# A change to a kernel

A Trainium2 kernel in raw Bass. Each change is traced through the code before it is run; then its result is given, and at the end why.

## The inputs

From the reference program:

~~~python
kernel_name = 'mk_early_fusion_d1_tok_img1024_r4_fcc297'
~~~

The reference program's inputs, by name, type and shape:

~~~text
x: float32 [32, 96, 96, 3]
txt: float32 [32, 77, 256]
L0_tok_W: float32 [256, 768]
L0_tok_b: float32 [256]
L0_attn_Wq: float32 [256, 256]
L0_attn_Wk: float32 [256, 256]
L0_attn_Wv: float32 [256, 256]
L0_attn_Wo: float32 [256, 256]
L0_ffn_phi_w: float32 [2048, 256]
L0_ffn_phi_b: float32 [2048]
L0_ffn_expert_w: float32 [64, 256, 256]
L0_ffn_expert_b: float32 [64, 256]
~~~

## The kernel

This version passes the check below. Parts that the changes do not touch are left out, as marked.

~~~python
import numpy as np
import concourse.bass as bass
from concourse import mybir
from contextlib import ExitStack
F32 = mybir.dt.float32
F32R = mybir.dt.float32r
ALU = mybir.AluOpType
ACT = mybir.ActivationFunctionType
AX_X = mybir.AxisListType.X
BATCH, PATCHES, WORDS, C = 32, 36, 77, 256
T = PATCHES + WORDS
TOKENS = BATCH * T
PDIM = 16 * 16 * 3
KP = PDIM // 128
KC = C // 128
HEADS, DH = 16, 16
EXPERTS, SLOTS = 64, 32
E = EXPERTS * SLOTS
EB = E // 128
# ... lines 20 to 25 left out
FULL_TILES = TOKENS // 128
TAIL = TOKENS - FULL_TILES * 128
TILES = FULL_TILES + 1
TG = 4
# ... lines 30 to 40 left out
def val(n):
    return n if isinstance(n, int) else n.k * n.per + n.rest
def head_of(g, j):
    return 8 * (g // 2) + 2 * j + g % 2
def embed(nc, patches, wt, bias_row, emb, loads):
    tiles = BATCH * PATCHES // 128
    with ExitStack() as ctx:
        sb = lambda name, shape, dt=F32: ctx.enter_context(nc.sbuf_tensor(f"embed_{name}", shape, dt))
        sem = lambda name: ctx.enter_context(nc.semaphore(f"embed_{name}"))
# ... lines 50 to 54 left out
        acc = [ctx.enter_context(nc.psum_tensor(f"embed_acc{i}", [128, C], F32)) for i in range(2)]
# ... lines 56 to 89 left out
        def _(pe):
            pe.wait_ge(w_in, 16)
            for t in range(tiles):
# ... lines 93 to 95 left out
                for k in range(KP):
                    last = nc.tensor.matmul(acc[t % 2][:], px[:, t % 2, k, :], wt_sb[:, k, :],
# ... lines 98 to 107 left out
def attend(nc, emb, txt, rope_cos, rope_sin, ident, wqk, wv, wo, h2):
    (wqk_hi, wqk_lo), (wv_hi, wv_lo), (wo_hi, wo_lo) = wqk, wv, wo
    with ExitStack() as ctx:
        sb = lambda name, shape, dt=F32: ctx.enter_context(nc.sbuf_tensor(f"attend_{name}", shape, dt))
        pb = lambda name, shape: ctx.enter_context(nc.psum_tensor(f"attend_{name}", shape, F32))
        sem = lambda name: ctx.enter_context(nc.semaphore(f"attend_{name}"))
# ... lines 114 to 120 left out
        xn = [sb(f"xn{i}", [T, C]) for i in range(2)]
        xt_hi = [sb(f"xt_hi{i}", [128, KC, T], F32R) for i in range(2)]
        xt_lo = [sb(f"xt_lo{i}", [128, KC, T], F32R) for i in range(2)]
# ... lines 124 to 138 left out
        p_turn = [pb(f"p_turn{i}", [128, 4, T]) for i in range(2)]
# ... lines 140 to 149 left out
        stats_ok, mv_ok, xn_ok = sem("stats_ok"), sem("mv_ok"), sem("xn_ok")
        var_ok, rstd_ok = sem("var_ok"), sem("rstd_ok")
        xt_ps_ok, xt_hi_ok, xt_lo_ok = sem("xt_ps_ok"), sem("xt_hi_ok"), sem("xt_lo_ok")
# ... lines 153 to 172 left out
        def _(sp):
            sp.dma_start(cos[:], rope_cos).then_inc(tables_in, 16)
            sp.dma_start(sin[:], rope_sin).then_inc(tables_in, 16)
            def load(dst, ld, b, par):
                sp.dma_start(dst[par][0:PATCHES, :], emb[bass.ds(val(b * PATCHES), PATCHES), :]).then_inc(ld[par], 16)
                sp.dma_start(dst[par][PATCHES:T, :], txt[bass.ds(val(b * WORDS), WORDS), :]).then_inc(ld[par], 16)
            for b in range(2):
                load(h_in, h_ld, b, b)
            def step(b, half, par, projects, turns, scores, finishes):
                if projects:
                    sp.wait_ge(xn_ok, val(b + 3))
                    if not isinstance(b, int) or b + 4 < BATCH:
                        load(h_in, h_ld, b + 4, par)
                if scores:
                    if not isinstance(b, int) or b >= 2:
                        sp.wait_ge(h2_ok, val(b - 1))
                    load(h_res, hr_ld, b, par)
                if finishes:
                    sp.wait_ge(h2_ok, val(b))
                    sp.dma_start(h2[bass.ds(val((b - 1) * T), T), :], h_out[1 - par][:]).then_inc(h2_out[1 - par], 16)
# ... lines 193 to 202 left out
        def _(dve):
# ... lines 204 to 225 left out
            def step(b, half, par, projects, turns, scores, finishes):
# ... lines 227 to 249 left out
                if projects:
# ... lines 251 to 256 left out
                    for e in range(2):
                        last = nc.vector.tensor_tensor(
# ... lines 259 to 286 left out
        def _(pool):
            pool.wait_ge(consts, 3)
            def step(b, half, par, projects, turns, scores, finishes):
                if projects:
                    pool.wait_ge(mv_ok, val(b + 3))
                    nc.gpsimd.tensor_tensor(mv[:, 1:2], mv[:, 1:2], eps[:], ALU.add).then_inc(var_ok, 1)
                    pool.wait_ge(var_ok, val(b + 3))
                    if not isinstance(b, int) or b >= -1:
                        pool.wait_ge(xn_ok, val(b + 2))
                    nc.gpsimd.tensor_tensor(rstd[:], mv[:, 1:2], power[:], ALU.pow).then_inc(rstd_ok, 1)
                    pool.wait_ge(rope_ok, val(b + 3))
                    if not isinstance(b, int) or b >= -1:
                        pool.wait_ge(hi_ok, val(2 * (b + 2)))
                    nc.gpsimd.tensor_tensor(turned[:], rope_a[:], rope_b[:], ALU.add).then_inc(turned_ok, 1)
                    for s, slot in ((0, 2), (1, 1)):
                        pool.wait_ge(hi_ok, val(2 * (b + 2) + s + 1))
                        nc.gpsimd.tensor_tensor(stack[par][:, s, :, slot * DH:(slot + 1) * DH].bitcast(F32R),
                                                turned[:, s * HEADS:(s + 1) * HEADS, :],
                                                stack[par][:, s, :, 0:DH], ALU.subtract).then_inc(lo_ok, 1)
# ... lines 306 to 308 left out
        def _(act):
            act.wait_ge(consts, 3)
            def exp_group(b, g):
                act.wait_ge(sub_ok, val(GROUPS * b + g + 1))
                nc.scalar.activation(prob[g % 2][:], prob[g % 2][:], ACT.Exp, scale=DH ** -0.5).then_inc(exp_ok, 1)
            def keep_prob_t(b, g):
# ... lines 315 to 317 left out
                nc.scalar.activation(prob_t[g % 2][:], p_turn[g % 2][0:T], ACT.Copy).then_inc(pt_ok, 1)
            def keep_qkt(b, par, n):
# ... lines 320 to 323 left out
                nc.scalar.activation(dst[:, 4 * (n % 2):4 * (n % 2) + 4, 0:T], p_turn[n % 2][:], ACT.Copy).then_inc(qkt_ok, 1)
            def step(b, half, par, projects, turns, scores, finishes):
# ... lines 326 to 328 left out
                if projects:
                    act.wait_ge(xt_ps_ok, val(b + 3))
                    if not isinstance(b, int) or b >= 0:
                        act.wait_ge(v_ps_ok, val(b + 1))
                    nc.scalar.activation(xt_hi[par][:], xt_ps, ACT.Copy).then_inc(xt_hi_ok, 1)
# ... lines 334 to 345 left out
                if turns:
# ... lines 347 to 351 left out
                    nc.scalar.activation(vp[1 - par][:, :, 0:DH], p_v[:, 0, :].rearrange("p (h d) -> p h d", d=DH),
                                         ACT.Copy).then_inc(v_ok, 1)
                if projects:
# ... lines 355 to 357 left out
                    for s, step_ in ((0, 1), (1, 2)):
                        dst = stack[par][:, s].rearrange("p h (r d) -> p h r d", d=DH)[:, :, 0:step_ + 1:step_, :]
                        src = turned[:, s * HEADS:(s + 1) * HEADS, :].unsqueeze(2).broadcast_to([T, HEADS, 2, DH])
                        nc.scalar.activation(dst.bitcast(F32R), src, ACT.Copy).then_inc(hi_ok, 1)
                if finishes:
# ... lines 363 to 365 left out
                    nc.scalar.activation(ont_hi[:], xt_ps, ACT.Copy).then_inc(ont_hi_ok, 1)
                if scores:
# ... lines 368 to 370 left out
                    nc.scalar.activation(ot_sb[:], p_ot[:], ACT.Copy).then_inc(ot_ok, 1)
            steps(act, step)
        @block.tensor
        def _(pe):
            pe.wait_ge(consts, 3)
            def score(b, par, g):
# ... lines 377 to 379 left out
                for j in range(GH):
                    h = head_of(g, j)
                    last = nc.tensor.matmul(p_score[g % 2][:, j, :], qt[par][base:base + 3 * DH, h // 2, 0:T],
                                            kt[par][base:base + 3 * DH, h // 2, :], start=True, stop=True)
                last.then_inc(score_ok, 1)
            def turn_probs(b, g):
                pe.wait_ge(exp_ok, val(GROUPS * b + g + 1))
                for j in range(GH):
                    last = nc.tensor.transpose(p_turn[g % 2][0:T, j, :], prob[g % 2][:, j, :], ident[0:T, 0:T])
                last.then_inc(pt_ps_ok, 1)
            def weigh_values(b, par, g):
                pe.wait_ge(pt_ok, val(GROUPS * b + g + 1))
                for j in range(GH):
                    last = nc.tensor.matmul(p_ot[32 * j:32 * j + 32, g, :], vp[par][:, head_of(g, j), :],
                                            prob_t[g % 2][:, j, :], start=True, stop=True)
                last.then_inc(pv_ok, 1)
            def turn_qk(b, par, n):
                for i in range(4):
                    hp = 4 * (n % 2) + i
                    last = nc.tensor.transpose(p_turn[n % 2][:, i, :],
                                               stack[1 - par][:, n // 2, 2 * hp:2 * hp + 2, :], ident[0:T, 0:T])
                last.then_inc(qkt_ps_ok, 1)
            def split_product(out, hi, lo, w_hi, w_lo):
                n = 0
                for a, w in ((hi, w_hi), (hi, w_lo), (lo, w_hi)):
                    for k in range(KC):
                        last = nc.tensor.matmul(out, a[:, k, :], w[:, k, :], start=n == 0, stop=n == 3 * KC - 1)
                        n += 1
                return last
            def step(b, half, par, projects, turns, scores, finishes):
# ... lines 410 to 414 left out
                if projects:
                    pe.wait_ge(xn_ok, val(b + 3))
                    if not first or b >= -1:
                        pe.wait_ge(xt_lo_ok, val(b + 2))
                    if not first or b >= 2:
                        pe.wait_ge(ont_lo_ok, val(b - 1))
                    for k in range(KC):
                        last = nc.tensor.transpose(xt_ps[:, k, :], xn[par][:, 128 * k:128 * k + 128], ident[0:T, 0:T])
                    last.then_inc(xt_ps_ok, 1)
# ... lines 424 to 429 left out
                if projects:
                    pe.wait_ge(xt_lo_ok, val(b + 3))
                    if not first or b >= -1:
                        pe.wait_ge(rope_ok, val(b + 2))
                    split_product(p_qk[:], xt_hi[par], xt_lo[par], wqk_hi, wqk_lo).then_inc(qk_ok, 1)
# ... lines 435 to 452 left out
                if turns:
# ... lines 454 to 463 left out
                    split_product(p_v[:, 0, :], xt_hi[1 - par], xt_lo[1 - par], wv_hi, wv_lo).then_inc(v_ps_ok, 1)
                if finishes:
                    pe.wait_ge(ot_ok, val(b))
                    if projects:
                        pe.wait_ge(xt_lo_ok, val(b + 3))
                    for g in range(GROUPS):
                        last = nc.tensor.transpose(p_misc[0:T, 128 * g:128 * g + 128], ot_sb[:, g, :], ident[:, :])
                    last.then_inc(o_ps_ok, 1)
                    pe.wait_ge(on_ok, val(b))
                    for k in range(KC):
                        last = nc.tensor.transpose(xt_ps[:, k, :], on[:].rearrange("p g j d -> p (g j d)")[:, 128 * k:128 * k + 128],
                                                   ident[0:T, 0:T])
                    last.then_inc(ont_ps_ok, 1)
# ... lines 477 to 481 left out
def dispatch(nc, h2, phi, slot_bias, ident, xacc, ct_out):
    phi_hi, phi_lo = phi
    bias_rows, bias_ones = slot_bias
    with ExitStack() as ctx:
        sb = lambda name, shape, dt=F32: ctx.enter_context(nc.sbuf_tensor(f"dispatch_{name}", shape, dt))
        pb = lambda name, shape: ctx.enter_context(nc.psum_tensor(f"dispatch_{name}", shape, F32))
        sem = lambda name: ctx.enter_context(nc.semaphore(f"dispatch_{name}"))
        RING = 2 * TG
        h_t = [sb(f"h_t{i}", [128, C]) for i in range(2)]
        xn = [sb(f"xn{i}", [128, C]) for i in range(2)]
        x = [sb(f"x{i}", [128, C]) for i in range(RING)]
        stats, mv, rstd, power = sb("stats", [128, 6]), sb("mv", [128, 2]), sb("rstd", [128, 1]), sb("power", [128, 1])
        eps = sb("eps", [128, 1])
        xt_hi, xt_lo = sb("xt_hi", [128, KC, 128], F32R), sb("xt_lo", [128, KC, 128], F32R)
        dmax, cmax = sb("dmax", [128, EXPERTS]), sb("cmax", [128, SLOTS])
        dsum, csum = sb("dsum", [128, 2, EXPERTS]), sb("csum", [128, 2, SLOTS])
        disp = [sb(f"disp{i}", [128, EXPERTS, SLOTS]) for i in range(RING)]
        comb = [sb(f"comb{i}", [128, EXPERTS, SLOTS]) for i in range(2)]
        ct = [sb(f"ct{i}", [128, EB, 128]) for i in range(2)]
        logits = pb("logits", [128, EXPERTS, SLOTS])
        p_turn = [pb(f"p_turn{i}", [128, 4, 128]) for i in range(2)]
        p_sum = [pb(f"p_sum{i}", [128, 2, C]) for i in range(2)]
        NB = 4
        XB = EXPERTS // NB
        bank = lambda c: slice(c * XB, (c + 1) * XB)
        consts = sem("consts")
        h_ld, ct_st = [sem("h_ld0"), sem("h_ld1")], [sem("ct_st0"), sem("ct_st1")]
        stats_ok, mv_ok, var_ok, rstd_ok, x_ok = sem("stats_ok"), sem("mv_ok"), sem("var_ok"), sem("rstd_ok"), sem("x_ok")
        xt_ps_ok, xt_hi_ok, xt_lo_ok = sem("xt_ps_ok"), sem("xt_hi_ok"), sem("xt_lo_ok")
        logit_ok, dmax_ok, dsub_ok, cmax_ok, csub_ok = sem("logit_ok"), sem("dmax_ok"), sem("dsub_ok"), sem("cmax_ok"), sem("csub_ok")
        dexp_ok, cexp_ok, dsum_ok, csum_ok = sem("dexp_ok"), sem("cexp_ok"), sem("dsum_ok"), sem("csum_ok")
        drec_ok, crec_ok, disp_ok, comb_ok = sem("drec_ok"), sem("crec_ok"), sem("disp_ok"), sem("comb_ok")
        kept_ok = sem("kept_ok")
        ct_ps_ok, ct_ok, sum_ok, acc_ok = sem("ct_ps_ok"), sem("ct_ok"), sem("sum_ok"), sem("acc_ok")
        block = ctx.enter_context(nc.Block())
        UNITS = EB // 2
# ... lines 518 to 524 stand in the diff
                    step(Count(k, RING, c), lambda n, c=c: Count(k, TG, (c + n) // 2), c, 128)
# ... lines 526 to 531 stand in the diff
            if not static(t):
                return [(2 * t - UNITS + i, PER * (c % TG) + i) for i in range(PER)]
            if t < TG:
                return []
            g = FULL_TILES // TG - 1 + t - FULL_TILES
            return [(UNITS * g + u, u) for u in range(UNITS)]
        @block.sync
        def _(sp):
            def load(t, par, rows=128):
                sp.dma_start(h_t[par][0:rows], h2[bass.ds(val(t * 128), rows), :]).then_inc(h_ld[par], 16)
            load(0, 0)
            load(1, 1)
            def store(t, par, rows):
                for q in range(4):
                    sp.wait_ge(ct_ok, val(4 * t + q + 1))
# ... lines 547 to 559 stand in the diff
            for t in range(-1, TG):
                step(t, None, t, 128)
            with sp.Fori(0, (FULL_TILES - 2 * TG) // TG) as k:
                for c in range(TG, 2 * TG):
                    step(Count(k, TG, c), None, c, 128)
            for t in range(FULL_TILES - TG, FULL_TILES + 2):
                step(t, None, t, 128)
            sp.wait_ge(ct_st[0], 64 * ((TILES + 1) // 2))
            sp.wait_ge(ct_st[1], 64 * (TILES // 2))
        @block.vector
        def _(dve):
            for i in range(2):
                nc.vector.memset(xacc[:, i * EB // 2:(i + 1) * EB // 2, :], 0.0).then_inc(acc_ok, 1)
            nc.vector.memset(eps[:], EPS)
            nc.vector.memset(power[:], -0.5).then_inc(consts, 1)
            dve.wait_ge(acc_ok, 2)
            def norm(n, par, xc, rows, half):
                dve.wait_ge(h_ld[par], val(16 * (half + 1)))
                nc.vector.bn_stats(stats[0:rows], h_t[par][0:rows]).then_inc(stats_ok, 1)
                dve.drain()
                nc.vector.bn_aggr(mv[0:rows], stats[0:rows]).then_inc(mv_ok, 1)
            def norm_end(n, par, xc, rows):
                dve.wait_ge(rstd_ok, val(n + 1))
                if not static(n) or n >= 2:
                    dve.wait_ge(kept_ok, val(n - 1))
                    dve.wait_ge(xt_ps_ok, val(n - 1))
                nc.vector.tensor_scalar(xn[xc % 2][0:rows], h_t[par][0:rows], mv[0:rows, 0:1], rstd[0:rows],
                                        ALU.subtract, ALU.mult).then_inc(x_ok, 1)
            def keep_sum(s, u):
                dve.wait_ge(sum_ok, val(s + 1))
# ... lines 590 to 608 stand in the diff
                        dve.wait_ge(ct_ps_ok, val(4 * (t - 1)))
                    for b in range(NB):
# ... lines 611 to 652 stand in the diff
                    d = disp[c % RING][0:rows]
                    nc.gpsimd.tensor_tensor(d, d, dsum[0:rows, 1].unsqueeze(2).broadcast_to([rows, EXPERTS, SLOTS]),
                                            ALU.mult).then_inc(disp_ok, 1)
                    pool.wait_ge(crec_ok, val(t + 1))
                    m = comb[c % 2][0:rows]
                    nc.gpsimd.tensor_tensor(m, m, csum[0:rows, 1].unsqueeze(1).broadcast_to([rows, EXPERTS, SLOTS]),
                                            ALU.mult).then_inc(comb_ok, 1)
            steps(pool, step)
# ... lines 661 to 753 stand in the diff
                        for n_th, d in enumerate(tiles):
                            last = nc.tensor.matmul(p_sum[u % 2][:, i, :],
# ... lines 756 to 761 stand in the diff
        sb = lambda name, shape, dt=F32: ctx.enter_context(nc.sbuf_tensor(f"experts_{name}", shape, dt))
        pb = lambda name, shape: ctx.enter_context(nc.psum_tensor(f"experts_{name}", shape, F32))
        sem = lambda name: ctx.enter_context(nc.semaphore(f"experts_{name}"))
        RING = 8
        w = [sb(f"w{i}", [128, EPB, KC, C]) for i in range(RING)]
        eb = sb("eb", [128, EB, C])
        stats, mv, rstd = sb("stats", [128, EB, 6]), sb("mv", [128, EB, 2]), sb("rstd", [128, EB])
        power = sb("power", [128, EB])
        xs = sb("xs", [128, EB, C])
        xst = [sb(f"xst{i}", [128, KC, 128]) for i in range(2)]
        y = sb("y", [128, 2, C])
        p_t = [pb(f"p_t{i}", [128, KC, 128]) for i in range(2)]
        p_y = [pb(f"p_y{i}", [128, C]) for i in range(2)]
        eb_in, w_in = sem("eb_in"), [sem(f"w_in{i}") for i in range(RING)]
        clip_ok, stats_ok, mv_ok, var_ok, rstd_ok = sem("clip_ok"), sem("stats_ok"), sem("mv_ok"), sem("var_ok"), sem("rstd_ok")
        consts, norm_ok, tanh_ok, t_ps_ok, t_ok = sem("consts"), sem("norm_ok"), sem("tanh_ok"), sem("t_ps_ok"), sem("t_ok")
        y_ps_ok, y_ok, hi_ok, lo_ok = sem("y_ps_ok"), sem("y_ok"), sem("hi_ok"), sem("lo_ok")
        block = ctx.enter_context(nc.Block())
        @block.sync
        def _(sp):
            for j in range(EPB):
                sp.dma_start(eb[SLOTS * j:SLOTS * (j + 1)], ebias[j:j + 1].broadcast_to([SLOTS, EB, C])).then_inc(eb_in, 16)
            for i in range(EB):
                if i >= RING:
                    sp.wait_ge(y_ps_ok, i - RING + 1)
                sp.dma_start(w[i % RING][:], wexp[i]).then_inc(w_in[i % RING], 16)
        @block.vector
        def _(dve):
            nc.vector.memset(power[:], -0.5).then_inc(consts, 1)
            nc.vector.tensor_scalar(xacc[:], xacc[:], CLIP_LO, CLIP_HI, ALU.max, ALU.min).then_inc(clip_ok, 1)
            dve.wait_ge(clip_ok, 1)
            for i in range(EB):
                nc.vector.bn_stats(stats[:, i], xacc[:, i]).then_inc(stats_ok, 1)
            dve.wait_ge(stats_ok, EB)
            for i in range(EB):
                nc.vector.bn_aggr(mv[:, i], stats[:, i]).then_inc(mv_ok, 1)
            dve.wait_ge(rstd_ok, 1)
            for i in range(EB):
                nc.vector.tensor_scalar(xs[:, i], xacc[:, i], mv[:, i, 0:1], rstd[:, i:i + 1], ALU.subtract,
# ... lines 801 to 808 left out
        def _(pool):
            pool.wait_ge(consts, 1)
            pool.wait_ge(mv_ok, EB)
            nc.gpsimd.tensor_scalar(mv[:, :, 1], mv[:, :, 1], EPS, None, ALU.add).then_inc(var_ok, 1)
            pool.wait_ge(var_ok, 1)
            nc.gpsimd.tensor_tensor(rstd[:], mv[:, :, 1], power[:], ALU.pow).then_inc(rstd_ok, 1)
            for i in range(EB):
                pool.wait_ge(hi_ok, i + 1)
                nc.gpsimd.tensor_tensor(y_lo[:, i], y[:, i % 2], y_hi[:, i].bitcast(F32), ALU.subtract).then_inc(lo_ok, 1)
            pool.wait_ge(lo_ok, EB)
        @block.scalar
        def _(act):
# ... lines 821 to 823 left out
            for i in range(EB + 1):
                if i < EB:
# ... lines 826 to 828 left out
                    nc.scalar.activation(xst[i % 2][:], p_t[i % 2][:], ACT.Copy).then_inc(t_ok, 1)
                if i >= 1:
                    act.wait_ge(y_ok, i)
                    nc.scalar.activation(y_hi[:, i - 1], y[:, (i - 1) % 2], ACT.Copy).then_inc(hi_ok, 1)
        @block.tensor
        def _(pe):
            for i in range(EB + 1):
                if i < EB:
# ... lines 837 to 839 left out
                    for k in range(KC):
                        last = nc.tensor.transpose(p_t[i % 2][:, k], xs[:, i, 128 * k:128 * k + 128], ident[:, :])
                    last.then_inc(t_ps_ok, 1)
                if i >= 1:
                    n = i - 1
                    pe.wait_ge(t_ok, val(n + 1))
                    pe.wait_ge(w_in[n % RING], val(16 * (n // RING + 1)))
                    if n >= 2:
                        pe.wait_ge(y_ok, val(n - 1))
                    for k in range(KC):
                        for j in range(EPB):
                            last = nc.tensor.matmul(p_y[n % 2][SLOTS * j:SLOTS * (j + 1), :],
                                                    xst[n % 2][:, k, SLOTS * j:SLOTS * (j + 1)],
                                                    w[n % RING][:, j, k, :], start=k == 0, stop=k == KC - 1)
                    last.then_inc(y_ps_ok, 1)
def combine(nc, ct_in, h2, y_hi, y_lo, out):
    with ExitStack() as ctx:
        sb = lambda name, shape, dt=F32: ctx.enter_context(nc.sbuf_tensor(f"combine_{name}", shape, dt))
        sem = lambda name: ctx.enter_context(nc.semaphore(f"combine_{name}"))
        RING = 4
        raw = [sb(f"raw{i}", [128, EB, 128]) for i in range(RING)]
        h_t = [sb(f"h_t{i}", [128, C]) for i in range(RING)]
# ... lines 862 to 864 left out
        p_o = [ctx.enter_context(nc.psum_tensor(f"combine_p_o{i}", [128, C], F32)) for i in range(2)]
        ld, h_ld, st = [sem(f"ld{i}") for i in range(RING)], [sem(f"h_ld{i}") for i in range(RING)], [sem("st0"), sem("st1")]
        hi_ok, lo_ok, mm_ok, o_ok = sem("hi_ok"), sem("lo_ok"), sem("mm_ok"), sem("o_ok")
        block = ctx.enter_context(nc.Block())
        static = lambda t: isinstance(t, int)
        def steps(eng, step):
            for t in range(RING):
                step(t, 0, t, 128)
            with eng.Fori(0, FULL_TILES // RING - 1) as k:
                for c in range(RING):
                    step(Count(k, RING, RING + c), Count(k, 1, 1), c, 128)
            step(FULL_TILES, FULL_TILES // RING, 0, TAIL)
        @block.sync
        def _(sp):
            def step(t, turn, c, rows):
                if not static(t) or t >= RING:
                    sp.wait_ge(lo_ok, val(t - RING + 1))
                sp.dma_start(raw[c][:, :, 0:rows], ct_in[bass.ds(val(t * 128), 128), :, 0:rows]).then_inc(ld[c], 16)
                if not static(t) or t >= RING:
                    sp.wait_ge(o_ok, val(t - RING + 1))
                sp.dma_start(h_t[c][0:rows], h2[bass.ds(val(t * 128), rows), :]).then_inc(h_ld[c], 16)
            steps(sp, step)
        @block.scalar
        def _(act):
            def step(t, turn, c, rows):
                act.wait_ge(ld[c], val(16 * (turn + 1)))
                if not static(t) or t >= 2:
                    act.wait_ge(mm_ok, val(t - 1))
                nc.scalar.activation(hi[c % 2][:, :, 0:rows], raw[c][:, :, 0:rows], ACT.Copy).then_inc(hi_ok, 1)
            steps(act, step)
        @block.vector
        def _(dve):
# ... lines 897 to 902 left out
            def step(t, turn, c, rows):
                dve.wait_ge(hi_ok, val(t + 1))
                if not static(t) or t >= 2:
                    dve.wait_ge(mm_ok, val(t - 1))
                nc.vector.tensor_tensor(lo[c % 2][:, :, 0:rows], raw[c][:, :, 0:rows], hi[c % 2][:, :, 0:rows].bitcast(F32),
                                        ALU.subtract).then_inc(lo_ok, 1)
                if not static(t) or t >= 1:
                    finish(t - 1, turn if c else turn - 1, (c - 1) % RING, 128)
            steps(dve, step)
            finish(FULL_TILES, FULL_TILES // RING, 0, TAIL)
        @block.gpsimd
        def _(pool):
            def step(t, turn, c, rows):
                pool.wait_ge(o_ok, val(t + 1))
                pool.dma_start(out[bass.ds(val(t * 128), rows), :], o[c % 2][0:rows]).then_inc(st[c % 2], 16)
            steps(pool, step)
            pool.wait_ge(st[0], 16 * ((TILES + 1) // 2))
            pool.wait_ge(st[1], 16 * (TILES // 2))
        @block.tensor
        def _(pe):
            def step(t, turn, c, rows):
                pe.wait_ge(lo_ok, val(t + 1))
                if not static(t) or t >= 2:
                    pe.wait_ge(o_ok, val(t - 1))
                n = 0
                for a, y in ((hi, y_hi), (hi, y_lo), (lo, y_hi)):
                    for e in range(EB):
                        last = nc.tensor.matmul(p_o[c % 2][0:rows], a[c % 2][:, e, 0:rows], y[:, e, :],
                                                start=n == 0, stop=n == 3 * EB - 1)
                        n += 1
                last.then_inc(mm_ok, 1)
            steps(pe, step)
def program(nc, patches, txt, wt, tok_b, wqk, wv, wo, phi, phi_b, wexp, ebias, rope_cos, rope_sin, identity, out):
    emb = nc.dram_tensor("emb", (BATCH * PATCHES, C), F32, kind="Internal").ap()
    h2 = nc.dram_tensor("h2", (TOKENS, C), F32, kind="Internal").ap()
    ct = nc.dram_tensor("combine_t", (TILES * 128, EB, 128), F32, kind="Internal").ap()
    def parts(ctx, name, shape):
        return [ctx.enter_context(nc.sbuf_tensor(f"{name}_{part}", shape, F32R)) for part in ("hi", "lo")]
    with nc.sbuf_tensor("ident", [128, 128], F32) as ident, nc.sbuf_tensor("xacc", [128, EB, C], F32) as xacc:
        with ExitStack() as slots:
            phi_parts = parts(slots, "phi", [128, KC, E])
            bias_rows = slots.enter_context(nc.sbuf_tensor("bias_rows", [64, E], F32R))
            bias_ones = slots.enter_context(nc.sbuf_tensor("bias_ones", [64, 128], F32R))
            load_constants(nc, identity, ident, phi_b, bias_rows, bias_ones)
            with ExitStack() as projections:
                wqk_parts = parts(projections, "wqk", [128, KC, 2 * C])
                wv_parts = parts(projections, "wv", [128, KC, C])
                wo_parts = parts(projections, "wo", [128, KC, C])
                embed(nc, patches, wt, tok_b, emb, [(wqk, *wqk_parts), (wv, *wv_parts), (wo, *wo_parts),
                                                    (phi, *phi_parts)])
                attend(nc, emb, txt, rope_cos, rope_sin, ident, wqk_parts, wv_parts, wo_parts, h2)
            dispatch(nc, h2, phi_parts, (bias_rows, bias_ones), ident, xacc, ct)
        with ExitStack() as outputs:
            y_parts = parts(outputs, "y", [128, EB, C])
            experts(nc, xacc, wexp, ebias, ident, *y_parts)
            combine(nc, ct, h2, *y_parts, out)
def load_constants(nc, identity, ident, phi_b, bias_rows, bias_ones):
    with (nc.sbuf_tensor("bias_raw", [64, E], F32) as raw, nc.semaphore("in_ok") as in_ok,
          nc.semaphore("hi_ok") as hi_ok, nc.semaphore("zero_ok") as zero_ok, nc.semaphore("lo_ok") as lo_ok,
          nc.sbuf_tensor("bias_hi", [64, E], F32R) as hi, nc.Block() as block):
        @block.sync
        def _(sp):
            sp.dma_start(ident[:], identity).then_inc(in_ok, 16)
            sp.dma_start(raw[:], phi_b.broadcast_to([64, E])).then_inc(in_ok, 16)
        @block.vector
        def _(dve):
            nc.vector.memset(bias_rows[:].bitcast(F32), 0.0)
            nc.vector.memset(bias_ones[:].bitcast(F32), 1.0).then_inc(zero_ok, 1)
# ... lines 971 to 1009 left out
~~~

## The check

Each version is built for the chip and then run in the instruction-level simulator with its race detector on. The run must end, and the outputs must be finite and agree with the reference within bounds. A version can fail by a data race, a semaphore race, a deadlock, NaN or inf, wrong values, a read of memory that it has not written, or a refusal by the build. The simulator fills memory that was never written with NaN and refuses most reads of bytes that still belong to an earlier tile.

## Change 1, to the kernel above

~~~diff
--- before.py
+++ after.py
@@ -518,7 +518,7 @@
         PER = UNITS // TG
         def steps(eng, step):
             straight = lambda t: step(t, lambda n: (t + n) // 2, t, TAIL if t == FULL_TILES else 128)
-            for t in range(-1, TG):
+            for t in range(-2, TG):
                 straight(t)
             with eng.Fori(0, (FULL_TILES - TG) // RING) as k:
                 for c in range(TG, TG + RING):
@@ -526,6 +526,10 @@
             straight(FULL_TILES)
             straight(FULL_TILES + 1)
         static = lambda t: isinstance(t, int)
+        def flags(t):
+            if not static(t):
+                return True, True, True, 128
+            return 0 <= t < TILES, 0 <= t + 1 < TILES, t + 2 < TILES, TAIL if t + 1 == FULL_TILES else 128
         def products_of(n, xc):
             return PER * (n - xc % TG) - UNITS
         def sums(t, c):
@@ -547,13 +551,12 @@
                     sp.dma_start(ct_out[bass.ds(val(t * 128), 128), 4 * q:4 * q + 4, 0:rows],
                                  ct[par][:, 4 * q:4 * q + 4, 0:rows]).then_inc(ct_st[par], 16)
             def step(t, half, c, rows):
-                if not static(t) or t + 3 < TILES:
-                    if static(t) and t < 0:
-                        sp.wait_ge(x_ok, 1)
-                        load(2, 0)
+                if not static(t) or t + 3 <= TILES:
+                    sp.wait_ge(x_ok, val(t + 2))
+                    if not static(t) or t + 3 < TILES:
+                        load(t + 3, (c + 3) % 2, TAIL if static(t) and t + 3 == FULL_TILES else 128)
                     else:
-                        sp.wait_ge(x_ok, val(t + 2))
-                        load(t + 3, (c + 3) % 2, TAIL if static(t) and t + 3 == FULL_TILES else 128)
+                        load(0, TILES % 2)
                 if not static(t) or t >= 1:
                     store(t - 1, (c + 1) % 2,
                           TAIL if static(t) and t - 1 == FULL_TILES else 128)
@@ -590,19 +593,26 @@
                 nc.vector.tensor_tensor(xacc[:, 2 * u:2 * u + 2, :], p_sum[u % 2][:], xacc[:, 2 * u:2 * u + 2, :],
                                         ALU.add).then_inc(acc_ok, 1)
             def step(t, half, c, rows):
-                live = not static(t) or 0 <= t < TILES
-                more = not static(t) or t + 1 < TILES
-                nrows = TAIL if static(t) and t + 1 == FULL_TILES else 128
+                live, nxt, ahead, nrows = flags(t)
+                def dispatch_in(b):
+                    dve.wait_ge(logit_ok, val(NB * t + b + 1))
+                    nc.vector.reduce_max(dmax[0:rows, bank(b)], logits[0:rows, bank(b), :], AX_X).then_inc(dmax_ok, 1)
+                    dve.wait_ge(dmax_ok, val(NB * t + b + 1))
+                    if b == 0 and (not static(t) or t >= RING):
+                        dve.wait_ge(acc_ok, val(products_of(t, c) + 2))
+                    nc.vector.tensor_tensor(disp[c % RING][0:rows, bank(b), :], logits[0:rows, bank(b), :],
+                                            dmax[0:rows, bank(b)].unsqueeze(2).broadcast_to([rows, XB, SLOTS]),
+                                            ALU.subtract).then_inc(dsub_ok, 1)
                 if live:
-                    for b in range(NB):
-                        dve.wait_ge(logit_ok, val(NB * t + b + 1))
-                        nc.vector.reduce_max(dmax[0:rows, bank(b)], logits[0:rows, bank(b), :], AX_X).then_inc(dmax_ok, 1)
-                        dve.wait_ge(dmax_ok, val(NB * t + b + 1))
-                        if b == 0 and (not static(t) or t >= RING):
-                            dve.wait_ge(acc_ok, val(products_of(t, c) + 2))
-                        nc.vector.tensor_tensor(disp[c % RING][0:rows, bank(b), :], logits[0:rows, bank(b), :],
-                                                dmax[0:rows, bank(b)].unsqueeze(2).broadcast_to([rows, XB, SLOTS]),
-                                                ALU.subtract).then_inc(dsub_ok, 1)
+                    dispatch_in(0)
+                    dispatch_in(1)
+                if nxt:
+                    dve.wait_ge(xt_hi_ok, val(t + 2))
+                    nc.vector.tensor_tensor(xt_lo[:, :, 0:nrows], p_turn[0][:, 0:KC, 0:nrows],
+                                            xt_hi[:, :, 0:nrows].bitcast(F32), ALU.subtract).then_inc(xt_lo_ok, 1)
+                if live:
+                    dispatch_in(2)
+                    dispatch_in(3)
                     nc.vector.reduce_max(cmax[0:rows], logits[0:rows].rearrange("p n s -> p s n"), AX_X).then_inc(cmax_ok, 1)
                     dve.wait_ge(cmax_ok, val(t + 1))
                     if not static(t) or t >= 2:
@@ -611,42 +621,38 @@
                         nc.vector.tensor_tensor(comb[c % 2][0:rows, bank(b), :], logits[0:rows, bank(b), :],
                                                 cmax[0:rows].unsqueeze(1).broadcast_to([rows, XB, SLOTS]),
                                                 ALU.subtract).then_inc(csub_ok, 1)
-                if more:
-                    norm(t + 1, (c + 1) % 2, c + 1, nrows, half(1))
+                if ahead:
+                    norm(t + 2, c % 2, c + 2, 128 if not static(t) or t + 2 < FULL_TILES else TAIL, half(2))
                 if live:
                     dve.wait_ge(dexp_ok, val(2 * (t + 1)))
                     if not static(t) or t >= 1:
                         dve.wait_ge(disp_ok, val(t))
                     nc.vector.reduce_sum(dsum[0:rows, 0], disp[c % RING][0:rows], AX_X).then_inc(dsum_ok, 1)
-                if more:
-                    norm_end(t + 1, (c + 1) % 2, c + 1, nrows)
+                if ahead:
+                    norm_end(t + 2, c % 2, c + 2, 128)
                 if live:
                     dve.wait_ge(dsum_ok, val(t + 1))
                     nc.vector.reciprocal(dsum[0:rows, 1], dsum[0:rows, 0]).then_inc(drec_ok, 1)
+                for s, u in sums(t, c):
+                    keep_sum(s, u)
+                if live:
                     dve.wait_ge(cexp_ok, val(2 * (t + 1)))
                     if not static(t) or t >= 1:
                         dve.wait_ge(comb_ok, val(t))
                     nc.vector.reduce_sum(csum[0:rows, 0], comb[c % 2][0:rows].rearrange("p n s -> p s n"), AX_X).then_inc(csum_ok, 1)
                     dve.wait_ge(csum_ok, val(t + 1))
                     nc.vector.reciprocal(csum[0:rows, 1], csum[0:rows, 0]).then_inc(crec_ok, 1)
-                if more:
-                    dve.wait_ge(xt_hi_ok, val(t + 2))
-                    nc.vector.tensor_tensor(xt_lo[:, :, 0:nrows], p_turn[0][:, 0:KC, 0:nrows],
-                                            xt_hi[:, :, 0:nrows].bitcast(F32), ALU.subtract).then_inc(xt_lo_ok, 1)
-                for s, u in sums(t, c):
-                    keep_sum(s, u)
             steps(dve, step)
         @block.gpsimd
         def _(pool):
             pool.wait_ge(consts, 1)
             def step(t, half, c, rows):
-                live = not static(t) or 0 <= t < TILES
-                more = not static(t) or t + 1 < TILES
-                nrows = TAIL if static(t) and t + 1 == FULL_TILES else 128
-                if more:
-                    pool.wait_ge(mv_ok, val(t + 2))
+                live, nxt, ahead, nrows = flags(t)
+                if ahead:
+                    nrows = TAIL if static(t) and t + 2 == FULL_TILES else 128
+                    pool.wait_ge(mv_ok, val(t + 3))
                     nc.gpsimd.tensor_tensor(mv[0:nrows, 1:2], mv[0:nrows, 1:2], eps[0:nrows], ALU.add).then_inc(var_ok, 1)
-                    pool.wait_ge(var_ok, val(t + 2))
+                    pool.wait_ge(var_ok, val(t + 3))
                     nc.gpsimd.tensor_tensor(rstd[0:nrows], mv[0:nrows, 1:2], power[0:nrows], ALU.pow).then_inc(rstd_ok, 1)
                 if live:
                     pool.wait_ge(drec_ok, val(t + 1))
@@ -661,93 +667,74 @@
         @block.scalar
         def _(act):
             def step(t, half, c, rows):
-                live = not static(t) or 0 <= t < TILES
-                more = not static(t) or t + 1 < TILES
-                nrows = TAIL if static(t) and t + 1 == FULL_TILES else 128
-                two = lambda i: slice(2 * i * XB, 2 * (i + 1) * XB)
-                if live:
-                    for i in range(2):
-                        act.wait_ge(dsub_ok, val(NB * t + 2 * i + 2))
-                        d = disp[c % RING][0:rows, two(i), :]
-                        nc.scalar.activation(d, d, ACT.Exp).then_inc(dexp_ok, 1)
-                    for i in range(2):
-                        act.wait_ge(csub_ok, val(NB * t + 2 * i + 2))
-                        m = comb[c % 2][0:rows, two(i), :]
-                        nc.scalar.activation(m, m, ACT.Exp).then_inc(cexp_ok, 1)
-                if not static(t) or t >= 1:
-                    prow = TAIL if static(t) and t - 1 == FULL_TILES else 128
-                    for q in range(4):
-                        act.wait_ge(ct_ps_ok, val(4 * (t - 1) + q + 1))
-                        if q == 0 and (not static(t) or t >= 3):
-                            act.wait_ge(ct_st[(c + 1) % 2], val(64 * half(-1)))
-                        nc.scalar.activation(ct[(c + 1) % 2][:, 4 * q:4 * q + 4, 0:prow], p_turn[q % 2][:, :, 0:prow],
-                                             ACT.Copy).then_inc(ct_ok, 1)
-                if more:
-                    act.wait_ge(xt_ps_ok, val(t + 2))
-                    if not static(t) or t >= 0:
-                        act.wait_ge(logit_ok, val(NB * (t + 1)))
-                    nc.scalar.activation(xt_hi[:, :, 0:nrows], p_turn[0][:, 0:KC, 0:nrows], ACT.Copy).then_inc(xt_hi_ok, 1)
+                live, nxt, ahead, nrows = flags(t)
+                prow = TAIL if static(t) and t - 1 == FULL_TILES else 128
+                def exp_half(buf, before, done, i):
+                    act.wait_ge(before, val(NB * t + 2 * i + 2))
+                    part = buf[0:rows, 2 * i * XB:2 * (i + 1) * XB, :]
+                    nc.scalar.activation(part, part, ACT.Exp).then_inc(done, 1)
+                def keep_quarter(q):
+                    act.wait_ge(ct_ps_ok, val(4 * (t - 1) + q + 1))
+                    if q == 0 and (not static(t) or t >= 3):
+                        act.wait_ge(ct_st[(c + 1) % 2], val(64 * half(-1)))
+                    nc.scalar.activation(ct[(c + 1) % 2][:, 4 * q:4 * q + 4, 0:prow], p_turn[q % 2][:, :, 0:prow],
+                                         ACT.Copy).then_inc(ct_ok, 1)
                 if live:
                     act.wait_ge(x_ok, val(t + 1))
                     if not static(t) or t >= RING:
                         act.wait_ge(acc_ok, val(products_of(t, c) + 2))
                     nc.scalar.activation(x[c % RING][0:rows], xn[c % 2][0:rows], ACT.Copy).then_inc(kept_ok, 1)
+                if nxt:
+                    act.wait_ge(xt_ps_ok, val(t + 2))
+                    nc.scalar.activation(xt_hi[:, :, 0:nrows], p_turn[0][:, 0:KC, 0:nrows], ACT.Copy).then_inc(xt_hi_ok, 1)
+                if live:
+                    exp_half(disp[c % RING], dsub_ok, dexp_ok, 0)
+                if not static(t) or t >= 1:
+                    keep_quarter(0)
+                    keep_quarter(1)
+                if live:
+                    exp_half(disp[c % RING], dsub_ok, dexp_ok, 1)
+                    exp_half(comb[c % 2], csub_ok, cexp_ok, 0)
+                if not static(t) or t >= 1:
+                    keep_quarter(2)
+                    keep_quarter(3)
+                if live:
+                    exp_half(comb[c % 2], csub_ok, cexp_ok, 1)
             steps(act, step)
         @block.tensor
         def _(pe):
-            def step(t, half, c, rows):
-                live = not static(t) or 0 <= t < TILES
-                more = not static(t) or t + 1 < TILES
-                nrows = TAIL if static(t) and t + 1 == FULL_TILES else 128
-                if live:
-                    pe.wait_ge(xt_lo_ok, val(t + 1))
-                    for b in range(NB):
-                        if not static(t) or t >= 1:
-                            pe.wait_ge(csub_ok, val(NB * (t - 1) + b + 1))
-                        out = logits[0:rows, bank(b), :]
-                        cols = slice(512 * b, 512 * (b + 1))
-                        nc.tensor.matmul(out, bias_ones[:, 0:rows], bias_rows[:, cols], start=True, stop=False)
-                        for i, (a, w) in enumerate(((xt_hi, phi_hi), (xt_hi, phi_lo), (xt_lo, phi_hi))):
-                            for k in range(KC):
-                                last = nc.tensor.matmul(out, a[:, k, 0:rows], w[:, k, cols], start=False,
-                                                        stop=i == 2 and k == KC - 1)
-                        last.then_inc(logit_ok, 1)
-                if not static(t) or t >= 1:
-                    prow = TAIL if static(t) and t - 1 == FULL_TILES else 128
+            def turn_x(t, c, nrows):
+                pe.wait_ge(x_ok, val(t + 2))
+                if not static(t) or t >= 2:
+                    pe.wait_ge(ct_ok, val(4 * (t - 2) + 3))
+                for k in range(KC):
+                    last = nc.tensor.transpose(p_turn[0][:, k, 0:nrows], xn[(c + 1) % 2][0:nrows, 128 * k:128 * k + 128],
+                                               ident[0:nrows, 0:nrows])
+                last.then_inc(xt_ps_ok, 1)
+            def turn_weights(t, c, q):
+                prow = TAIL if static(t) and t - 1 == FULL_TILES else 128
+                flat = comb[(c + 1) % 2][0:prow].rearrange("p n s -> p (n s)")
+                if q == 0:
                     pe.wait_ge(comb_ok, val(t))
-                    flat = comb[(c + 1) % 2][0:prow].rearrange("p n s -> p (n s)")
-                    for q in range(4):
-                        if q >= 2:
-                            pe.wait_ge(ct_ok, val(4 * (t - 1) + q - 1))
-                        elif q == 0 and (not static(t) or t < TILES):
-                            pe.wait_ge(xt_lo_ok, val(t + 1))
-                        elif q == 0:
-                            pe.wait_ge(ct_ok, val(4 * (t - 1)))
-                        if q == 1 and (not static(t) or t >= 2):
-                            pe.wait_ge(ct_ok, val(4 * (t - 1)))
-                        for i in range(4):
-                            e = 4 * q + i
-                            last = nc.tensor.transpose(p_turn[q % 2][:, i, 0:prow], flat[:, 128 * e:128 * e + 128],
-                                                       ident[0:prow, 0:prow])
-                        last.then_inc(ct_ps_ok, 1)
-                if more:
-                    pe.wait_ge(x_ok, val(t + 2))
-                    if not static(t) or t >= 1:
-                        pe.wait_ge(ct_ok, val(4 * (t - 1) + 3))
-                    for k in range(KC):
-                        last = nc.tensor.transpose(p_turn[0][:, k, 0:nrows], xn[(c + 1) % 2][0:nrows, 128 * k:128 * k + 128],
-                                                   ident[0:nrows, 0:nrows])
-                    last.then_inc(xt_ps_ok, 1)
+                    if not static(t) or t + 1 < TILES:
+                        pe.wait_ge(xt_lo_ok, val(t + 2))
+                if (q > 0 or static(t) and t + 1 >= TILES) and (not static(t) or 4 * (t - 1) + q - 1 > 0):
+                    pe.wait_ge(ct_ok, val(4 * (t - 1) + q - 1))
+                for i in range(4):
+                    e = 4 * q + i
+                    last = nc.tensor.transpose(p_turn[q % 2][:, i, 0:prow], flat[:, 128 * e:128 * e + 128],
+                                               ident[0:prow, 0:prow])
+                last.then_inc(ct_ps_ok, 1)
+            def multiply_group(t, c, units):
                 tail = static(t) and t == FULL_TILES + 1
-                for m, (s, u) in enumerate(sums(t, c)):
-                    if tail:
-                        tiles, n = [FULL_TILES % RING], TAIL
-                    else:
-                        g = (c // TG + 1) % 2
-                        tiles, n = range(TG * g, TG * g + TG), 128
-                    if m == 0:
-                        pe.wait_ge(disp_ok, val(FULL_TILES + 1 if tail else t - c % TG))
-                        pe.wait_ge(kept_ok, val(FULL_TILES + 1 if tail else t - c % TG))
+                if tail:
+                    tiles, n = [FULL_TILES % RING], TAIL
+                else:
+                    g = (c // TG + 1) % 2
+                    tiles, n = range(TG * g, TG * g + TG), 128
+                for s, u in units:
+                    pe.wait_ge(disp_ok, val(FULL_TILES + 1 if tail else t - c % TG))
+                    pe.wait_ge(kept_ok, val(FULL_TILES + 1 if tail else t - c % TG))
                     pe.wait_ge(acc_ok, val(s + 1))
                     for i in range(2):
                         e = 2 * u + i
@@ -756,6 +743,34 @@
                                                     disp[d][0:n].rearrange("p n s -> p (n s)")[:, 128 * e:128 * e + 128],
                                                     x[d][0:n], start=n_th == 0, stop=n_th == len(tiles) - 1)
                     last.then_inc(sum_ok, 1)
+            def multiply_logits(t, nrows):
+                pe.wait_ge(xt_lo_ok, val(t + 2))
+                for b in range(NB):
+                    if not static(t) or t >= 0:
+                        pe.wait_ge(csub_ok, val(NB * t + b + 1))
+                    out = logits[0:nrows, bank(b), :]
+                    cols = slice(512 * b, 512 * (b + 1))
+                    nc.tensor.matmul(out, bias_ones[:, 0:nrows], bias_rows[:, cols], start=True, stop=False)
+                    for i, (a, w) in enumerate(((xt_hi, phi_hi), (xt_hi, phi_lo), (xt_lo, phi_hi))):
+                        for k in range(KC):
+                            last = nc.tensor.matmul(out, a[:, k, 0:nrows], w[:, k, cols], start=False,
+                                                    stop=i == 2 and k == KC - 1)
+                    last.then_inc(logit_ok, 1)
+            def step(t, half, c, rows):
+                live, nxt, ahead, nrows = flags(t)
+                units = sums(t, c)
+                if nxt:
+                    turn_x(t, c, nrows)
+                multiply_group(t, c, units[:1])
+                if not static(t) or t >= 1:
+                    turn_weights(t, c, 0)
+                    turn_weights(t, c, 1)
+                multiply_group(t, c, units[1:])
+                if not static(t) or t >= 1:
+                    turn_weights(t, c, 2)
+                    turn_weights(t, c, 3)
+                if nxt:
+                    multiply_logits(t, nrows)
             steps(pe, step)
 def experts(nc, xacc, wexp, ebias, ident, y_hi, y_lo):
     with ExitStack() as ctx:
~~~

### Trace

**Step 1. Hunks in order.**
- `steps`: starts at t=-2 on the engines that use it. The sync engine has its own loop.
- `flags(t)`: `live`, `nxt` (tile t+1), `ahead` (tile t+2), `nrows`.
- Sync: waits `x_ok` t+2, loads t+3 into `h_t[(c+3)%2]`, plus one dummy `load(0, TILES % 2)`.
- DVE: `xt_lo` moves between dispatch banks 1 and 2; norm runs two tiles ahead; `keep_sum` moves before the `csum` part.
- Pool: `mv`/`rstd` for t+2, semaphore counts t+3.
- ACT: keep of `x` and `xt_hi` first, exps interleaved with quarters; the `logit_ok` wait is gone.
- PE: `turn_x`, one product, quarters 0-1, other products, quarters 2-3, then logits of t+1.

Constants: TOKENS=3616, FULL_TILES=28, TAIL=32, TILES=29, RING=8, NB=4, UNITS=8, PER=2. Static t is -2..3, 28, 29; the loop covers 4..27.

**Step 2. Loads and the dummy.** Sync at t=-1 waits `x_ok`≥1 and loads tile 2 into `h_t[0]`. At t=10 it waits 12 (tile 11 normalised) and loads 13 into `h_t[1]`. At t=25 it loads tile 28, 32 rows, into slot 0. At t=26, t+3=29 equals TILES: wait 28, then load tile 0 into `h_t[1]`. Who consumes it? At t=27 `flags` returns `ahead` True, so DVE runs `norm` for 29, waiting `h_ld[1]` ≥ 16*(14+1)=240. Loads to parity 1 are tiles 1,3,..,27, which is 14, plus the dummy, 15: 240. Without the dummy this would hang; with it the count is exact. Each load follows consumption of the previous one on its semaphore, so increments do not mix. Tile 28 is normalised with 128 rows; rows 32..127 of `h_t[0]` hold tile 26, written and finite.

**Step 3. Prologue.** t=-2: only `ahead`, norm 0, `half(2)`=0, slot 0. Pool waits `mv_ok` 1, DVE waits `rstd_ok` 1, `x_ok` becomes 1. t=-1: PE `turn_x` waits `x_ok` 1; ACT copies `xt_hi`; DVE writes `xt_lo`, then norms tile 1. PE `multiply_logits(-1)` waits `xt_lo_ok` 1 and takes no `csub_ok`. At t=0 DVE waits `logit_ok` 1. All are met.

**Step 4. `xn` reuse.** `norm_end(t+2)` waits `kept_ok` t+1 and `xt_ps_ok` t+1. Tile t's transpose is `turn_x` of step t-1, giving exactly t+1; its copy is ACT's first act in step t, giving t+1. At t=27 the dummy writes `xn[1]`, while tile 28 sits in `xn[0]`. Both readers of the old slot are covered. `mv` and `rstd` have one copy each: the next `bn_aggr` follows the tensor_scalar that waited on `rstd_ok`, with a `dve.drain()` between the two.

**Step 5. Can `xt_hi` or `xt_lo` be overwritten while the logits of tile t still read them?** ACT lost `logit_ok` ≥ NB*(t+1), and DVE has waited only 4t+2 when it writes `xt_lo`. ACT waits `xt_ps_ok` t+2, raised by `turn_x(t)`, which stands on PE after all of `multiply_logits(t-1)`. The Trainium skill's TensorE page states that matmuls start and complete in program order, and a transpose is a matmul. So that value implies all four banks are done. DVE inherits it through `xt_hi_ok` t+2. DVE's earlier read of `xt_hi` precedes `xt_lo_ok` t+1, which PE waited before those logits. Ordered.

**Step 6. `p_turn` banks.** `turn_x(t)` writes `p_turn[0]` after `ct_ok` 4(t-2)+3, quarter 2 of tile t-2 evacuated. For t=0 and 1 the previous content was the x transpose, released by `xt_lo_ok` before the preceding logits. Quarter 0 waits `xt_lo_ok` t+2, after both ACT and DVE reads. Quarter 1 waits `ct_ok` 4(t-1), the old quarter 3; at t=1 that is 0 and skipped. Quarters 2 and 3 wait +1 and +2. At t=28 and 29 quarter 0 waits 4(t-1)-1 = 107 and 111, the old quarter 2. No bank conflict appears.

**Step 7. `logits` banks.** Four banks, plus two `p_turn` and two `p_sum`, make eight. Tile t+1's bank b waits `csub_ok` 4t+b+1; the disp subtractions and both maxima precede those comb subtractions on DVE, and the comb subtractions follow `cmax_ok`. ACT no longer touches `logits`. Reads of tile t+1 wait `logit_ok` per bank.

**Step 8. Rings and products.** At t=8 the disp and x writes wait `acc_ok` 2*8-8+2=10: the two memsets and sums 0..7, consumed in steps 4..7. At t=28 the wait is 50, sums 0..47, tiles 20..23 in slots 4..7. Product s waits `acc_ok` s+1, meaning sum s-2 drained its bank. `disp_ok` and `kept_ok` are now waited before every unit with values already reachable, t-c%4 (29 at t=29).

**Step 9. Is there a cycle in a middle step, t=10?** DVE does banks 0, 1, then needs `xt_hi_ok` 12. ACT needs `x_ok` 11, then `xt_ps_ok` 12. PE needs `x_ok` 12 from DVE step 9 and `ct_ok` 35 from ACT step 9. PE's first product needs the previous step's sums. Quarter 0 needs `comb_ok` 10 (Pool step 9) and `xt_lo_ok` 12. ACT exps disp half 0, keeps quarters 0, 1, then half 1; DVE gets `dexp_ok` 22. The comb subtraction needs `ct_ps_ok` 36, from PE step 9. PE runs the second product, quarters 2, 3; ACT releases `cexp_ok` 22 afterwards. DVE does its sums before waiting on that. No cycle.

**Step 10. t=28, eight units.** The first is s=48. PE then does quarters 0, 1, and s=49; s=50 needs `acc_ok` 51, so DVE must finish sum 48 in this same step. DVE reaches it after `dexp_ok` 58. ACT gives that after `keep_quarter(1)`, already available. `csum` needs `cexp_ok` 58, which follows quarter 3 and hence all eight products, but the keep_sum loop is placed before it. The suspected deadlock opens out. At t=29, s=56 needs `acc_ok` 57, `disp_ok` 29 and `kept_ok` 29, all from step 28; quarters use 32 rows.

**Step 11. Legality and values.** Operands are the former ones on the same engines. Tile 28's logits are written for 128 rows and read for 32. The dummy x is never transposed or kept. `Count`'s definition is left out, but the forms `t + n` and `4 * (t - 1) + q - 1` were already used; comparisons are short-circuited by `not static(t)`.

**Step 12. Weighing.** No fault was found. The riskiest access is the early overwrite of `xt_hi`/`xt_lo` without `logit_ok`; `act.wait_ge(xt_ps_ok, val(t + 2))` closes it through PE completion order. The second risk, the extra normalisation at t=27, is closed by `load(0, TILES % 2)`. The forecast is that the version passes.

Verdict before the run: it passes the check (chance of passing: 88 in 100).

### Result

The version passed the check.

## Why change 1 passed

A near version deadlocked:

~~~text
DeadlockException: Deadlock detected!
simulate(): machine quiescent with 41 timeline(s) still parked — deadlock:
  core 0 I-2675: parked on SemWait { wait: SyncWait { sync_type: semaphore, id: 187, ant_name: Some("dispatch_ct_ok"), wait_mode: sem_ge_imm, wait_value: Some(111), wait_reg: None }, receive_overhead_ns: 0 }
  core 0 I-3448: parked on SemWait { wait: SyncWait { sync_type: semaphore, id: 178, ant_name: Some("dispatch_cexp_ok"), wait_mode: sem_ge_imm, wait_value: Some(58), wait_reg: None }, receive_overhead_ns: 11 }
[cut]
~~~

From that version to this one:

~~~diff
--- before.py
+++ after.py
@@ -634,5 +634,5 @@
                     dve.wait_ge(dsum_ok, val(t + 1))
                     nc.vector.reciprocal(dsum[0:rows, 1], dsum[0:rows, 0]).then_inc(drec_ok, 1)
-                for s, u in sums(t, c)[:PER]:
+                for s, u in sums(t, c):
                     keep_sum(s, u)
                 if live:
@@ -643,6 +643,4 @@
                     dve.wait_ge(csum_ok, val(t + 1))
                     nc.vector.reciprocal(csum[0:rows, 1], csum[0:rows, 0]).then_inc(crec_ok, 1)
-                for s, u in sums(t, c)[PER:]:
-                    keep_sum(s, u)
             steps(dve, step)
         @block.gpsimd
~~~

The order is most fragile at t=28, where PE issues eight products, s=48 to 55, with seven of them after quarters 0 and 1. The two memsets give `acc_ok` 2, so sum s brings it to s+3, and `pe.wait_ge(acc_ok, val(s + 1))` makes product 52 need 53, that is sum 50.

In the near version DVE did only sums 48 and 49 (`[:PER]`, PER=2). It then waited `cexp_ok` 58 before the remaining sums. ACT raises 58 only after `keep_quarter(3)`. Quarters 2 and 3 follow `multiply_group(t, c, units[1:])` on PE, which stands at product 52. This closes the cycle PE, DVE, ACT.

The message prints `dispatch_cexp_ok` 58, DVE's wait. It also prints `dispatch_ct_ok` 111, most likely sync's `store` of tile 27: 4*27+2+1=111, while quarters 0 and 1 leave the count at 110. The PE and ACT waits are in the cut part.

`for s, u in sums(t, c):` ahead of the `cexp_ok` wait breaks the cycle. Sum 50 then no longer stands behind `cexp_ok` 58; the last ACT count that DVE waits for ahead of the sums is `dexp_ok` 58, which ACT reaches after `keep_quarter(1)`. In the loop steps there are only two sums, so the split moved nothing. The deciding rule, engines taking their streams in order with these counts, follows from the code; the message confirms the parked wait.

The trace in hindsight. Step 10 decided it: it found the t=28 chain through `cexp_ok` 58 and closed it by the place of the keep_sum loop, which is the near version's fault. Step 7 is false in "ACT no longer touches `logits`": ACT did not access `logits` before either; the removed `act.wait_ge(logit_ok, ...)` was only a wait guarding the `xt_hi` overwrite. Step 11 rests on the left-out `Count` definition. The pass settles, for the simulator, the doubts about the dummy load count (240), the `xt_hi` overwrite and the first and last steps. It settles nothing about a chip; that is not run.

To carry over. When accumulation steps move between waits in a software-pipelined kernel, trace the final step that carries more units than the steady loop (here eight against two), following each engine's order through its semaphore counts.
